# A change to a kernel

A Trainium2 kernel in Tile. Each change is traced through the code before it is run; then its result is given, and at the end why.

## The inputs

From the reference program:

~~~python
kernel_name = 'mk_adaln_d1_jaxref_r8_a389e4'
~~~

The reference program's inputs, by name, type and shape:

~~~text
L0_attn_x: float32 [16, 512, 128]
L0_attn_wq: float32 [128, 128]
L0_attn_bq: float32 [128]
L0_attn_wk: float32 [128, 128]
L0_attn_bk: float32 [128]
L0_attn_wv: float32 [128, 128]
L0_attn_bv: float32 [128]
L0_attn_wo: float32 [128, 128]
L0_attn_bo: float32 [128]
L0_ffn_gate_w: float32 [8, 128]
L0_ffn_w1: float32 [8, 128, 128]
L0_ffn_w2: float32 [8, 128, 128]
L0_ffn_w3: float32 [8, 128, 128]
L0_ffn_w1s: float32 [1, 128, 128]
L0_ffn_w2s: float32 [1, 128, 128]
L0_ffn_w3s: float32 [1, 128, 128]
L0_c: float32 [16, 128]
L0_wmod: float32 [128, 768]
~~~

## The kernel

This version passes the check below.

~~~python
import math
from contextlib import ExitStack
import numpy as np
import concourse.bass as bass
import concourse.tile as tile
from concourse import mybir
from concourse._compat import with_exitstack
F32 = mybir.dt.float32
BF16 = mybir.dt.bfloat16
I32 = mybir.dt.int32
AF = mybir.ActivationFunctionType
ALU = mybir.AluOpType
AX = mybir.AxisListType
PSUM = bass.MemoryType.PSUM
DRAM = bass.MemoryType.DRAM
P = 128
B, S, D = 16, 512, 128
H, DH, WINDOW = 16, 8, 32
E = 8
NT = S // P
QB = 64
NB = S // QB
QM = 32
KM = QM + 2 * WINDOW
U = 128
NU = S // U
G, J = 4, 4
SP = S + 2 * WINDOW
EPS = 1e-5
SCALE = DH ** -0.5
NEG = -1e30
GROUPS = (3, 3, 3, 3, 2)
SORTED = sum(GROUPS)
MAX_T = 4 * max(GROUPS)
QUAD = 4
def quads_of(nb):
    return -(-(2 * nb * NT + E - 1) // QUAD)
MAX_R = QUAD * quads_of(max(GROUPS))
@with_exitstack
def adaln_block(ctx: ExitStack, tc: tile.TileContext, x, wq, bq, wk, bk, wv, bv, wo, bo,
                gate_w, w1, w2, w3, w1s, w2s, w3s, c, wmod, k_wide, k_onehot, out):
    nc = tc.nc
    const = ctx.enter_context(tc.tile_pool(name="const", bufs=1))
    dram = ctx.enter_context(tc.tile_pool(name="dram", bufs=1, space=DRAM))
    x_p = ctx.enter_context(tc.tile_pool(name="x", bufs=6))
    wk_p = ctx.enter_context(tc.tile_pool(name="wk", bufs=3))
    def mm(o, lhsT, rhs, start=True, stop=True):
        nc.tensor.matmul(o, lhsT, rhs, start=start, stop=stop)
    small = const.tile([27, D], F32, name="small")
    nc.scalar.dma_start(out=small[0:16, :], in_=c)
    setup = ctx.enter_context(tc.tile_pool(name="setup", bufs=1))
    wmod_sb = wk_p.tile([P, QUAD, 3 * D], F32, tag="wg", name="wmod_sb", bufs=3).rearrange("p k c -> p (k c)")[:, 0 : 6 * D]
    nc.scalar.dma_start(out=wmod_sb, in_=wmod)
    n_first = 140
    wide_1 = const.tile([P, n_first], F32, name="wide_1")
    nc.sync.dma_start(out=wide_1, in_=k_wide[:, 0:n_first])
    ident = wide_1[:, 0:128]
    rank = wide_1[:, 128:136]
    head_of_row = wide_1[:, 136:140]
    xs = {}
    def load_x(b):
        if b < B:
            xs[b] = x_p.tile([P, NT, D], F32, tag="x", name=f"x{b}")
            nc.sync.dma_start(out=xs[b], in_=x[b].rearrange("(t p) d -> p t d", p=P))
    load_x(0)
    w_in_all = wk_p.tile([P, QUAD, D], F32, tag="xg", name="w_in", bufs=3)
    w_in = [w_in_all[:, n, :] for n in range(4)]
    nc.scalar.dma_start(out=w_in[0], in_=wq)
    nc.sync.dma_start(out=w_in[1], in_=wk)
    for n, v in enumerate((bq, bk)):
        nc.scalar.dma_start(out=small[24 + n : 25 + n, :], in_=v.unsqueeze(0))
    nc.sync.dma_start(out=small[16:24, :], in_=gate_w)
    nc.sync.dma_start(
        out=small[26:27, :].rearrange("o (n g c) -> o n g c", n=2, g=G),
        in_=bv.unsqueeze(0).rearrange("o (g n c) -> o n g c", n=2, g=G),
    )
    nc.sync.dma_start(out=w_in[2], in_=wv)
    packed = const.tile([P, k_onehot.shape[1]], BF16, name="packed")
    nc.sync.dma_start(out=packed, in_=k_onehot)
    ident_bf = packed[:, 0:128]
    query_of = packed[:, 128:256]
    band_m = packed[:, 256 : 256 + 3 * 4 * KM].rearrange("p (v i k) -> p v i k", v=3, i=4)
    n0 = 256 + 12 * KM
    band_w = packed[:, n0 : n0 + 2 * P].rearrange("p (h k) -> p h k", h=2)
    n0 += 2 * P
    add_w = packed[:, n0 : n0 + 3 * P].rearrange("p (v k) -> p v k", v=3)
    n0 += 3 * P
    pieces_0 = packed[:, n0 : n0 + 512]
    n0 += 512
    before = packed[:, n0 : n0 + P]
    n0 += P
    ones = packed[:, n0 : n0 + P]
    n0 += P
    onehot = packed[0 : 3 * E, n0 : n0 + E * P].rearrange("p (e k) -> p e k", e=E)
    load_x(1)
    wide_2 = const.tile([P, k_wide.shape[1] - n_first], F32, name="wide_2")
    nc.sync.dma_start(out=wide_2, in_=k_wide[:, n_first:])
    upto = wide_2[:, 0:64].rearrange("p (e k) -> p e k", e=E)
    count = wide_2[:, 64:192]
    full = wide_2[:, 192:208]
    load_x(2)
    nc.sync.dma_start(out=w_in[3], in_=wo)
    bo_rows = setup.tile([B, D], F32, name="bo_rows")
    nc.sync.dma_start(out=bo_rows, in_=bo.unsqueeze(0).to_broadcast([B, D]))
    ws_sb = const.tile([P, 3, D], F32, name="ws_sb")
    w1s_sb, w3s_sb, w2s_sb = (ws_sb[:, n, :] for n in range(3))
    experts = dram.tile([E, P, 3 * D], F32, name="experts")
    apart = const.tile([1, 1], F32, name="apart")
    zero = const.tile([P, D], F32, name="zero")
    neg_half = const.tile([P, NT], F32, name="neg_half")
    NPC = 5
    pieces_of = [const.tile([P, 4, G, 32], BF16, name=f"pieces{n}") for n in range(NPC)]
    NVO = 3
    v_own_of = [const.tile([P, 2, 4 * 8 * 32 + 16], F32, name=f"v_own{n}") for n in range(NVO)]
    smallT = const.tile([P, 27], F32, name="smallT")
    modT = const.tile([P, 6, B], F32, name="modT")
    wT = [const.tile([P, D], F32, name=f"wT{n}") for n in range(4)]
    wqT, wkT, wvT, woT = wT
    gate_wT = smallT[:, 16:24]
    bq_c, bk_c = (smallT[:, 24 + n : 25 + n] for n in range(2))
    mod_rows = dram.tile([B, 5, D], F32, name="mod_rows")
    def mod(m, b):
        return modT[:, m, b : b + 1]
    def rows_of(b, m0, m1, t):
        nc.sync.dma_start(
            out=t, in_=mod_rows[b : b + 1, m0:m1, :].rearrange("b m d -> b (m d)").to_broadcast([P, (m1 - m0) * D])
        )
    first_of = [sum(GROUPS[:g]) for g in range(len(GROUPS))] + list(range(SORTED, B))
    group_of = [g for g, nb in enumerate((*GROUPS, *[1] * (B - SORTED))) for _ in range(nb)]
    scores = [const.tile([P, nb * NT, E], F32, name=f"scores{g}") for g, nb in enumerate(GROUPS)]
    scores += [const.tile([P, NT, E], F32, name=f"scores_all{b}") for b in range(SORTED, B)]
    table = [dram.tile([MAX_R * P, D], F32, name=f"table{n}") for n in range(2)]
    result = [dram.tile([quads_of(nb) * QUAD * P, D], F32, name=f"result{g}") for g, nb in enumerate(GROUPS)]
    with ExitStack() as c1:
        act = c1.enter_context(tc.tile_pool(name="act", bufs=2))
        tiny = c1.enter_context(tc.tile_pool(name="tiny", bufs=4))
        ps_s = c1.enter_context(tc.tile_pool(name="ps_s", bufs=3, space=PSUM))
        ps_m = c1.enter_context(tc.tile_pool(name="ps_m", bufs=2, space=PSUM))
        def misc(name):
            return ps_m.tile([P, 512], F32, tag="m", name=name)
        def moments(b, name):
            stats = tiny.tile([P, NT, 6], F32, tag="stats", name=f"stats_{name}")
            mv = tiny.tile([P, NT, 2], F32, tag="mv", name=f"mv_{name}")
            for t in range(NT):
                nc.vector.bn_stats(stats[:, t, :], xs[b][:, t, :])
            for t in range(NT):
                nc.vector.bn_aggr(mv[:, t, :], stats[:, t, :])
            veps = tiny.tile([P, NT], F32, tag="veps", name=f"veps_{name}")
            rstd = tiny.tile([P, NT], F32, tag="rstd", name=f"rstd_{name}")
            shift = tiny.tile([P, NT], F32, tag="shift", name=f"shift_{name}")
            nc.gpsimd.tensor_scalar_add(veps, mv[:, :, 1], EPS)
            nc.gpsimd.tensor_tensor(rstd, veps, neg_half, ALU.pow)
            nc.gpsimd.tensor_scalar_mul(shift, mv[:, :, 0], -1.0)
            nc.gpsimd.tensor_tensor(shift, shift, rstd, ALU.mult)
            return rstd, shift
        def normalized(b, name, rstd, shift):
            xn = wk_p.tile([P, NT, D], F32, tag="xn", name=f"xn_{name}", bufs=1)
            for t in range(NT):
                nc.scalar.activation(
                    xn[:, t, :], xs[b][:, t, :], AF.Identity, bias=shift[:, t : t + 1], scale=rstd[:, t : t + 1]
                )
            return xn
        def transposed_to(ps, src):
            for t in range(NT):
                nc.tensor.transpose(ps[:, t * P : (t + 1) * P], src[:, t, :], ident)
        def padded(tag, b):
            t = act.tile([P, SP], F32, tag=tag, name=f"{tag}_{b}")
            nc.gpsimd.memset(t[:, 0:WINDOW], 0.0)
            nc.gpsimd.memset(t[:, SP - WINDOW : SP], 0.0)
            return t
        def turned_once(n, w):
            ps = misc(f"w_{n}")
            nc.tensor.transpose(ps[:, 0:D], w, ident)
            nc.vector.tensor_copy(wT[n], ps[:, 0:D])
        def modulated(m0, m1):
            ps = misc(f"mod_{m0}")
            for m in range(m0, m1):
                mm(ps[:, (m - m0) * B : (m - m0 + 1) * B], wmod_sb[:, m * D : (m + 1) * D], smallT[:, 0:B])
            nc.vector.tensor_copy(modT[:, m0:m1, :].rearrange("p m b -> p (m b)"), ps[:, 0 : (m1 - m0) * B])
        def before_first():
            half = setup.tile([B, D], F32, name="half")
            nc.scalar.activation(half, small[0:16, :], AF.Tanh, scale=0.5)
            turned_once(0, w_in[0])
            turned_once(1, w_in[1])
            nc.vector.scalar_tensor_tensor(half, half, 1.0, small[0:16, :], ALU.add, ALU.mult)
            nc.vector.tensor_scalar_mul(small[0:16, :], half, 0.5)
            ps = misc("small")
            nc.tensor.transpose(ps[:, 0:27], small, ident[0:27, 0:27])
            nc.vector.tensor_copy(smallT, ps[:, 0:27])
            modulated(0, 2)
            nc.vector.tensor_scalar_add(modT[:, 1, :], modT[:, 1, :], 1.0)
            turned_once(2, w_in[2])
        def zero_but_ones(t):
            nc.gpsimd.memset(t, 0.0)
            nc.gpsimd.memset(
                t[:, :, 0 : 4 * 8 * 32].rearrange("p s (m c) -> p s m c", c=32)[:, :, :, DH : DH + 1], 1.0
            )
        def operands():
            for t in v_own_of[:2]:
                zero_but_ones(t)
            for t in pieces_of[:2]:
                nc.gpsimd.tensor_copy(t.rearrange("p i g r -> p (i g r)"), pieces_0)
        def more_operands():
            for t in pieces_of[2:]:
                nc.gpsimd.tensor_copy(t.rearrange("p i g r -> p (i g r)"), pieces_0)
            zero_but_ones(v_own_of[2])
            nc.gpsimd.memset(zero, 0.0)
        def gate(t, shape, name):
            mag = setup.tile(shape, F32, name=f"mag_{name}")
            nc.vector.scalar_tensor_tensor(mag, t, -1.0, t, ALU.mult, ALU.max)
            nc.vector.tensor_scalar_max(mag, mag, 0.25)
            sign = setup.tile(shape, F32, name=f"sign_{name}")
            nc.vector.tensor_scalar(sign, t, 0.0, 2.0, ALU.is_ge, ALU.mult)
            nc.vector.scalar_tensor_tensor(t, sign, -1.0, mag, ALU.add, ALU.mult)
        def before_second():
            for n, w in enumerate((w1s, w3s, w2s)):
                nc.sync.dma_start(out=ws_sb[:, n, :], in_=w[0])
            ps = misc("rows")
            mm(ps[0:B, :], smallT[:, 0:B], wmod_sb[:, 2 * D : 6 * D])
            rows = wk_p.tile([P, QUAD, 3 * D], F32, tag="wg", name="setup_rows", bufs=3).rearrange("p k c -> p (k c)")[0:B, 0 : 5 * D]
            rows = rows.rearrange("b (m d) -> b m d", d=D)
            nc.vector.tensor_copy(rows[:, 0, :], ps[0:B, 0:D])
            nc.vector.tensor_copy(rows[:, 2:5, :].rearrange("p m d -> p (m d)"), ps[0:B, D : 4 * D])
            nc.vector.tensor_scalar_add(rows[:, 3, :], rows[:, 3, :], 1.0)
            for m in (0, 4):
                gate(rows[:, m, :], [B, D], f"rows{m}")
            yield
            wo_pairs = wk_p.tile([P, QUAD, D], F32, tag="xg", name="wo_pairs", bufs=3)[:, 0, :]
            nc.vector.tensor_copy(
                wo_pairs.rearrange("p (n g c) -> p n g c", n=2, g=G),
                w_in[3].rearrange("p (g n c) -> p n g c", n=2, g=G),
            )
            turned_once(3, wo_pairs)
            bv_c = setup.tile([P, B], F32, name="bv_c")
            nc.vector.tensor_copy(bv_c, smallT[:, 26:27].to_broadcast([P, B]))
            ps = misc("bo")
            mm(ps[0:B, 0:D], bv_c, wT[3])
            nc.vector.tensor_tensor(rows[:, 1, :], ps[0:B, 0:D], bo_rows, ALU.add)
            nc.vector.tensor_tensor(rows[:, 1, :], rows[:, 1, :], rows[:, 0, :], ALU.mult)
            nc.sync.dma_start(out=mod_rows[:, :, :], in_=rows)
            yield
            modulated(5, 6)
            gate(modT[:, 5, :], [P, B], "cols")
        def experts_and_zeros():
            for n, w in enumerate((w1, w3, w2)):
                nc.sync.dma_start(out=experts[:, :, n * D : (n + 1) * D], in_=w)
                yield
            for t in table:
                for n in range(0, MAX_R, 8):
                    nc.sync.dma_start(
                        out=t.rearrange("(r p) d -> p r d", p=P)[:, n : n + 8, :],
                        in_=zero.unsqueeze(1).to_broadcast([P, 8, D]),
                    )
                    yield
        class Batch:
            pass
        def project(b):
            m = made[b] = Batch()
            stat = moments(b, f"a{b}")
            yield
            xn = normalized(b, f"a{b}", *stat)
            yield
            m.hT = hT = padded("hT", b)
            ps = misc(f"xnT_{b}")
            transposed_to(ps, xn)
            nc.scalar.activation(hT[:, WINDOW : WINDOW + S], ps, AF.Identity, bias=mod(0, b), scale=mod(1, b))
            yield
            ps = misc(f"q_{b}")
            mm(ps, wqT, hT[:, WINDOW : WINDOW + S])
            qT = wk_p.tile([P, S], F32, tag="qT", name=f"qT_{b}", bufs=1)
            nc.scalar.activation(qT, ps, AF.Identity, bias=bq_c)
            m.q_own = act.tile([P, S // QM, J, QM], F32, tag="q_own", name=f"q_own_{b}")
            def separate(j):
                scaled = nc.vector.tensor_scalar_mul if b == 0 and j % 2 else nc.scalar.mul
                scaled(m.q_own[:, :, j, :], qT.rearrange("p (i q) -> p i q", q=QM), head_of_row[:, j : j + 1])
            yield
            separate(0)
            separate(1)
            yield
            ps = misc(f"k_{b}")
            mm(ps, wkT, hT[:, WINDOW : WINDOW + S])
            m.kT = kT = padded("kT", b)
            nc.scalar.activation(kT[:, WINDOW : WINDOW + S], ps, AF.Identity, bias=bk_c)
            separate(2)
            separate(3)
        def project_v(b):
            m = made[b]
            hT = m.hT
            m.v_own = []
            for half in range(2):
                ps = misc(f"v_{b}_{half}")
                for n in range(4):
                    i = half * 4 + n
                    mm(ps[:, n * D : (n + 1) * D], hT[:, i * QB : i * QB + P], wvT)
                t = v_own_of[(2 * b + half) % NVO]
                nc.scalar.copy(
                    t[:, :, 0 : 4 * 8 * 32].rearrange("p s (m c) -> p m s c", c=32)[:, :, :, 0:DH],
                    ps.rearrange("p (m s c) -> p m s c", s=2, c=DH),
                )
                m.v_own += [(t.rearrange("p s c -> p (s c)"), 8 * n) for n in range(4)]
                yield
        def edge(u):
            return 0 if u == 0 else 2 if u == NU - 1 else 1
        spare = []
        def score_banks(name):
            t = [ps_s.tile([P, 2, 512], F32, tag="s", name=f"{name}_{n}") for n in range(2)]
            return t, [t[g // 2][:, g % 2, :] for g in range(G)]
        def row_max(b, u, kT, q_own):
            neg = tiny.tile([P, 4, G], F32, tag="neg", name=f"neg_{b}_{u}")
            tiles, bank = score_banks(f"s_{b}_{u}")
            spare.append(tiles[1])
            for g in range(G):
                r = slice(32 * g, 32 * g + 32)
                mm(bank[g][:, 0 : 4 * KM], query_of[r], band_m[r, edge(u)].rearrange("p i k -> p (i k)"),
                   stop=False)
            for i in range(4):
                n = 4 * u + i
                for g in range(G):
                    r = slice(32 * g, 32 * g + 32)
                    mm(bank[g][:, i * KM : (i + 1) * KM], q_own[r, n].rearrange("p j q -> p (j q)"),
                       kT[r, n * QM : n * QM + KM], start=False, stop=i == 3)
            for n in range(2):
                nc.vector.tensor_reduce(
                    neg[:, :, 2 * n : 2 * n + 2].rearrange("p i g -> p g i"),
                    tiles[n][:, :, 0 : 4 * KM].rearrange("p g (i k) -> p g i k", i=4),
                    AX.X, ALU.max, negate=True,
                )
            pieces = pieces_of[(b * NU + u) % NPC]
            for n in range(3):
                nc.gpsimd.tensor_copy(pieces[:, :, :, n], neg)
                if n < 2:
                    nc.gpsimd.tensor_tensor(neg, neg, pieces[:, :, :, n], ALU.subtract)
            return pieces
        def shifts(b, u, pieces):
            ps = misc(f"neg_{b}_{u}")
            for i in range(4):
                mm(ps[:, i * P : (i + 1) * P], pieces[:, i].rearrange("p g r -> p (g r)"), ident_bf)
            sh = wk_p.tile([P, 512], BF16, tag="sh", name=f"sh_{b}_{u}")
            nc.scalar.copy(sh, ps)
            return sh
        def weights(b, u, kT, q_own, sh):
            tiles, bank = score_banks(f"t_{b}_{u}")
            rows = [slice(32 * g, 32 * g + 32) for g in range(G)]
            for h in range(2):
                for g in range(G):
                    mm(bank[g].rearrange("p (a h c) -> p a h c", a=2, h=2)[:, :, h, :],
                       band_w[rows[g], h, :], query_of[rows[g]].unsqueeze(1).to_broadcast([32, 2, P]),
                       start=h == 0, stop=False)
            for a in range(2):
                for g in range(G):
                    k0 = (2 * u + a) * QB
                    mm(bank[g][:, a * 256 : (a + 1) * 256], kT[rows[g], k0 : k0 + P],
                       q_own[rows[g], 4 * u + 2 * a : 4 * u + 2 * a + 2].rearrange("p h j q -> p (h j q)"),
                       start=False, stop=False)
            for g in range(G):
                mm(bank[g], add_w[rows[g], edge(u), :], sh[rows[g]], start=False)
            w = wk_p.tile([P, G, 512], F32, tag="w", name=f"w_{b}_{u}", bufs=2)
            def exp(n):
                nc.scalar.activation(w[:, 2 * n : 2 * n + 2, :], tiles[n], AF.Exp, scale=SCALE)
            exp(0)
            return w, lambda: exp(1)
        def average(b, u, w, v_own):
            t = spare.pop() if spare else ps_s.tile([P, 2, 512], F32, tag="s", name=f"o_{b}_{u}")
            spare.clear()
            w = w.rearrange("p g (a h j q) -> p g a h j q", a=2, h=2, j=J)
            for a in range(2):
                c = slice(4 * KM + a * QB, 4 * KM + (a + 1) * QB)
                v, m0 = v_own[2 * u + a]
                for s in range(2):
                    for n in range(2):
                        for g in range(G):
                            k0 = s * 4 * 8 * 32 + (m0 + 2 * g + n) * 32
                            mm(t[32 * g : 32 * g + 32, n, c], v[:, k0 : k0 + 32], w[:, g, a, :, 2 * n + s, :],
                               start=s == 0, stop=s == 1)
            raw = wk_p.tile([P, 2, U], F32, tag="raw", name=f"raw_{b}_{u}", bufs=2)
            nc.scalar.copy(raw, t[:, :, 4 * KM : 4 * KM + U])
            return raw
        def divide(b, u, raw, o):
            ps = misc(f"raw_{b}_{u}")
            for n in range(2):
                nc.tensor.transpose(ps[:, n * P : (n + 1) * P], raw[:, n, :], ident)
            both = ps[:, 0 : 2 * P].rearrange("p (k c) -> p k c", c=16)
            rec = tiny.tile([P, H], F32, tag="rec", name=f"rec_{b}_{u}", bufs=2)
            nc.vector.reciprocal(rec, both[:, :, DH])
            nc.vector.tensor_tensor(
                o[:, u, :].rearrange("p (k c) -> p k c", c=DH), both[:, :, 0:DH],
                rec.unsqueeze(2).to_broadcast([P, H, DH]), ALU.mult,
            )
        def load_rows(b):
            m = made[b]
            m.rows = wk_p.tile([P, 5, D], F32, tag="mb", name=f"mb_{b}", bufs=2)
            rows_of(b, 0, 5, m.rows.rearrange("p m d -> p (m d)"))
        def prepare(b):
            m = made[b]
            m.woT = wk_p.tile([P, D], F32, tag="wog", name=f"wog_{b}", bufs=2)
            nc.gpsimd.tensor_tensor(m.woT, woT, m.rows[:, 0, :], ALU.mult)
            nc.gpsimd.tensor_tensor(xs[b], xs[b], m.rows[:, 1, :].unsqueeze(1).to_broadcast([P, NT, D]), ALU.add)
        def finish(b):
            m = made[b]
            mb = m.rows[:, 2:5, :]
            ps = misc(f"oT_{b}")
            transposed_to(ps, m.o)
            oT = wk_p.tile([P, S], F32, tag="oT", name=f"oT_{b}", bufs=1)
            nc.scalar.copy(oT, ps)
            yield
            ps = misc(f"y_{b}")
            for t in range(NT):
                mm(ps[:, t * D : (t + 1) * D], oT[:, t * P : (t + 1) * P], m.woT)
            flat = xs[b].rearrange("p t d -> p (t d)")
            nc.vector.tensor_tensor(flat, ps, flat, ALU.add)
            stat = moments(b, f"f{b}")
            yield
            xn = normalized(b, f"f{b}", *stat)
            yield
            h2 = h2_of[b] = wk_p.tile([P, NT, D], F32, tag="h2", name=f"h2_{b}", bufs=4)
            for m, op in ((1, ALU.mult), (0, ALU.add)):
                nc.vector.tensor_tensor(h2, xn if m else h2, mb[:, m, :].unsqueeze(1).to_broadcast([P, NT, D]), op)
            yield
            ps = misc(f"h2T_{b}")
            transposed_to(ps, h2)
            h2T = h2T_of[b] = wk_p.tile([P, S], F32, tag="h2T", name=f"h2T_{b}", bufs=2)
            nc.scalar.copy(h2T, ps)
            yield
            ps = misc(f"lg_{b}")
            for t in range(NT):
                mm(ps[:, t * E : (t + 1) * E], h2T[:, t * P : (t + 1) * P], gate_wT)
            n = b - first_of[group_of[b]]
            nc.scalar.copy(
                scores[group_of[b]][:, n * NT : (n + 1) * NT, :].rearrange("p t e -> p (t e)"),
                ps[:, 0 : NT * E],
            )
            if b >= SORTED:
                routes[group_of[b]] = scores_of(b)
                return
            yield
            h = gated(f"sh_{b}", lambda o, w: mm(o, w, h2T), w1s_sb, w3s_sb)
            yield
            ps = misc(f"ys_{b}")
            for t in range(NT):
                mm(ps[:, t * D : (t + 1) * D], h[:, t * P : (t + 1) * P], w2s_sb)
            y = wk_p.tile([P, S], F32, tag="y", name=f"ysg_{b}", bufs=2)
            nc.vector.tensor_tensor(
                y.rearrange("p (t d) -> p t d", d=D), ps.rearrange("p (t d) -> p t d", d=D),
                mb[:, 2, :].unsqueeze(1).to_broadcast([P, NT, D]), ALU.mult,
            )
            nc.vector.tensor_tensor(flat, flat, y, ALU.add)
            nc.sync.dma_start(out=out[b].rearrange("(t p) d -> p t d", p=P), in_=xs[b])
            yield
        h2_of, h2T_of = {}, {}
        def gated(name, both, w_silu, w_mul):
            t = ps_s.tile([P, 2, 512], F32, tag="s", name=f"uv_{name}")
            both(t[:, 0, :], w_silu)
            both(t[:, 1, :], w_mul)
            a = wk_p.tile([P, 512], F32, tag="g", name=f"g_{name}", bufs=2)
            nc.scalar.activation(a, t[:, 0, :], AF.Tanh, scale=0.5)
            nc.vector.scalar_tensor_tensor(a, a, 1.0, t[:, 0, :], ALU.add, ALU.mult)
            h = wk_p.tile([P, 512], F32, tag="h", name=f"h_{name}", bufs=2)
            nc.vector.scalar_tensor_tensor(h, a, 0.5, t[:, 1, :], ALU.mult, ALU.mult)
            return h
        def choices(new, sc, n, top, one):
            def bc(t):
                return t.unsqueeze(2).to_broadcast([P, n, E])
            def best(p, k):
                m = top[:, k, :]
                nc.vector.tensor_reduce(m, p, AX.X, ALU.max)
                eq = new("r_eq", ["n", E])
                nc.vector.tensor_tensor(eq, p, bc(m), ALU.is_equal)
                nc.vector.tensor_tensor(eq, eq, rank.unsqueeze(1).to_broadcast([P, n, E]), ALU.mult)
                first = new("r_first", ["n"])
                nc.vector.tensor_reduce(first, eq, AX.X, ALU.max)
                one.append(new(f"r_one{k}", ["n", E]))
                nc.vector.tensor_tensor(one[k], eq, bc(first), ALU.is_equal)
            m = new("r_m", ["n"])
            nc.vector.tensor_reduce(m, sc, AX.X, ALU.max)
            nc.vector.tensor_tensor(sc, sc, bc(m), ALU.subtract)
            yield
            nc.scalar.activation(sc, sc, AF.Exp)
            yield
            tot = new("r_tot", ["n"])
            nc.vector.tensor_reduce(tot, sc, AX.X, ALU.add)
            nc.vector.reciprocal(tot, tot)
            nc.vector.tensor_tensor(sc, sc, bc(tot), ALU.mult)
            best(sc, 0)
            yield
            rest = new("r_rest", ["n", E])
            nc.vector.scalar_tensor_tensor(rest, one[0], -2.0, sc, ALU.mult, ALU.add)
            best(rest, 1)
        def maker(n, nr, g):
            def new(tag, shape, dtype=F32, bufs=1):
                most = math.prod({"n": MAX_T, "r": MAX_R}.get(k, k) for k in shape)
                shape = [{"n": n, "r": nr}.get(k, k) for k in shape]
                t = tiny.tile([P, most], dtype, tag=tag, name=f"{tag}_{g}", bufs=bufs)[:, 0 : math.prod(shape)]
                if len(shape) == 1:
                    return t
                names = "abc"[: len(shape)]
                return t.rearrange(
                    f"p ({' '.join(names)}) -> p {' '.join(names)}", **{x: k for x, k in zip(names[1:], shape[1:])}
                )
            return new
        scores_T = {}
        def scores_of(b):
            sc = scores[group_of[b]]
            new = maker(NT, 1, group_of[b])
            one = []
            yield from choices(new, sc, NT, new("r_top", [2, "n"]), one)
            nc.vector.tensor_tensor(one[0], one[0], one[1], ALU.add)
            nc.vector.tensor_tensor(sc, sc, one[0], ALU.mult)
            p = tiny.tile([P, NT, 3, E], BF16, tag="r_pieces", name=f"r_pieces_{b}", bufs=2)
            for k in range(3):
                nc.vector.tensor_copy(p[:, :, k, :], sc)
                if k < 2:
                    nc.vector.tensor_tensor(sc, sc, p[:, :, k, :], ALU.subtract)
            yield
            ps = misc(f"scT_{b}")
            for t in range(NT):
                mm(ps[0 : 3 * E, t * P : (t + 1) * P], p[:, t].rearrange("p k e -> p (k e)"), ident_bf)
            sT = tiny.tile([3 * E, S], BF16, tag="scT", name=f"scT_{b}", bufs=2)
            nc.scalar.copy(sT, ps[0 : 3 * E, :])
            yield
            scores_T[b] = sT
        def route(g):
            nb, b0 = GROUPS[g], first_of[g]
            n, nr, n_e = nb * NT, quads_of(nb) * QUAD, 4 * nb
            sc = scores[g]
            new = maker(n, nr, g)
            r = sorts[g] = Batch()
            r.top = new("r_top", [2, "n"])
            one = []
            yield from choices(new, sc, n, r.top, one)
            mk = new("r_mk", ["n", E], BF16)
            nc.vector.tensor_tensor(mk, one[0], one[1], ALU.add)
            cnt = new("r_cnt", [E])
            nc.vector.tensor_reduce(cnt, mk.rearrange("p n e -> p e n"), AX.X, ALU.add)
            cnt_b = new("r_cntb", [E], BF16)
            nc.vector.tensor_copy(cnt_b, cnt)
            yield
            yield
            ps = misc(f"rk_{g}")
            mm(ps[:, 0 : n * E], before, mk.rearrange("p n e -> p (n e)"), stop=n == 1)
            for k in range(1, n):
                mm(ps[:, k * E : n * E], ones, mk[:, 0 : n - k].rearrange("p n e -> p (n e)"), start=False, stop=k == n - 1)
            mm(ps[:, 256 : 256 + E], ones, cnt_b)
            cmp_ = new("r_cmp", [E, 16])[:, :, 0:n_e]
            nc.vector.tensor_tensor(
                cmp_, ps[:, 256 : 256 + E].unsqueeze(2).to_broadcast([P, E, n_e]),
                full[:, 0:n_e].unsqueeze(1).to_broadcast([P, E, n_e]), ALU.is_gt,
            )
            tiles = new("r_tiles", [E])
            nc.vector.tensor_reduce(tiles, cmp_, AX.X, ALU.add)
            sq = new("r_sq", [E, E])
            nc.vector.tensor_tensor(sq, upto, tiles.unsqueeze(1).to_broadcast([P, E, E]), ALU.mult)
            ends = new("r_ends", [E])
            nc.vector.tensor_reduce(ends, sq, AX.X, ALU.add)
            start = new("r_start", [E])
            nc.vector.tensor_tensor(start, ends, tiles, ALU.subtract)
            slot = new("r_slot", ["n", E])
            nc.vector.scalar_tensor_tensor(
                slot, start.unsqueeze(1).to_broadcast([P, n, E]), float(P),
                ps[:, 0 : n * E].rearrange("p (n e) -> p n e", e=E), ALU.mult, ALU.add,
            )
            yield
            pos = new("r_pos", [2, "n"])
            for k in range(2):
                nc.vector.tensor_tensor(one[k], one[k], slot, ALU.mult)
                nc.vector.tensor_reduce(pos[:, k, :], one[k], AX.X, ALU.add)
            r.pos = new("r_posi", [2, "n"], I32, bufs=3)
            nc.vector.tensor_copy(r.pos, pos)
            past = new("r_past", ["r", E - 1])
            nc.vector.tensor_tensor(
                past, ends[:, 0 : E - 1].unsqueeze(1).to_broadcast([P, nr, E - 1]),
                count[:, 0:nr].unsqueeze(2).to_broadcast([P, nr, E - 1]), ALU.is_le,
            )
            expert = new("r_expert", ["r"])
            nc.vector.tensor_reduce(expert, past, AX.X, ALU.add)
            r.expert = new("r_experti", ["r"], I32, bufs=3)
            nc.vector.tensor_copy(r.expert, expert)
            scatters.append(scatter(g))
            yield
        def scatter(g):
            r = sorts[g]
            r.stored = []
            for b in range(first_of[g], first_of[g] + GROUPS[g]):
                n0 = (b - first_of[g]) * NT
                for k in range(2):
                    rows = None
                    for t in range(NT):
                        while t % 2 == 0 and not two_free():
                            yield
                        if rows is None:
                            rows = wk_p.tile([P, NT, D], F32, tag="rows", name=f"rows_{b}_{k}", bufs=2)
                            nc.gpsimd.tensor_tensor(
                                rows, h2_of[b], r.top[:, k, n0 : n0 + NT].unsqueeze(2).to_broadcast([P, NT, D]),
                                ALU.mult,
                            )
                        nc.gpsimd.memset(apart, 0.0)
                        stored = nc.gpsimd.indirect_dma_start(
                            out=table[g % 2][:, :],
                            out_offset=bass.IndirectOffsetOnAxis(ap=r.pos[:, k, n0 + t : n0 + t + 1], axis=0),
                            in_=rows[:, t, :], in_offset=None,
                        ).ins
                        tc.declare_no_dep(stored, group=f"stored{g}", reason="other rows")
                        tc.add_to_no_dep_group(f"stored{g}", stored)
                        r.stored.append(stored)
            yield
        sorts, scatters = {}, []
        n_places, window = [0], []
        def two_free():
            if not window:
                return False
            raw = window.pop()
            if raw is not None:
                nc.gpsimd.tensor_copy(apart, raw[0:1, 0, 0:1])
            return True
        def fetch_rows(g, q):
            r = sorts[g]
            x = wk_p.tile([P, QUAD, D], F32, tag="xg", name=f"xg_{g}_{q}", bufs=3)
            load = nc.sync.dma_start(
                out=x, in_=table[g % 2].rearrange("(t p) d -> p t d", p=P)[:, q * QUAD : (q + 1) * QUAD, :]
            ).ins
            for stored in r.stored:
                tc.add_manual_dep(
                    load, stored.name,
                    mybir.DependencyInfo(mybir.DependencyClass.Sync, mybir.DependencyReason.DATA), reason="rows",
                )
            return x
        def fetch_weights(g, q):
            w = wk_p.tile([P, QUAD, 3 * D], F32, tag="wg", name=f"wg_{g}_{q}", bufs=3)
            for k in range(QUAD):
                s = q * QUAD + k
                e = nc.sync.value_load(sorts[g].expert[0:1, s : s + 1], min_val=0, max_val=E - 1)
                nc.sync.dma_start(out=w[:, k, :], in_=experts[bass.ds(e, 1)].rearrange("e p c -> p (e c)"))
            return w
        def turned(g, q, x):
            ps = misc(f"xT_{g}_{q}")
            transposed_to(ps, x)
            xT = wk_p.tile([P, 512], F32, tag="xT", name=f"xT_{g}_{q}", bufs=2)
            nc.scalar.copy(xT, ps)
            return xT
        def hidden(g, q, xT, w):
            def both(o, n):
                for k in range(QUAD):
                    mm(o[:, k * P : (k + 1) * P], w[:, k, n * D : (n + 1) * D], xT[:, k * P : (k + 1) * P])
            return gated(f"{g}_{q}", both, 0, 1)
        def outcome(g, q, h, w):
            ps = misc(f"ye_{g}_{q}")
            for k in range(QUAD):
                mm(ps[:, k * D : (k + 1) * D], h[:, k * P : (k + 1) * P], w[:, k, 2 * D : 3 * D])
            y = wk_p.tile([P, QUAD, D], F32, tag="ye", name=f"ye_{g}_{q}", bufs=2)
            nc.scalar.copy(y.rearrange("p k d -> p (k d)"), ps)
            nc.scalar.dma_start(
                out=result[g].rearrange("(t p) d -> p t d", p=P)[:, q * QUAD : (q + 1) * QUAD, :], in_=y
            )
        def combined(g, b):
            r = sorts[g]
            ys = []
            for k in range(2):
                y = None
                for t in range(NT):
                    while t % 2 == 0 and not two_free():
                        yield
                    if y is None:
                        y = wk_p.tile([P, NT, D], F32, tag="yg", name=f"yg_{b}_{k}", bufs=4)
                    s = (b - first_of[g]) * NT + t
                    nc.gpsimd.indirect_dma_start(
                        out=y[:, t, :], out_offset=None, in_=result[g][:, :],
                        in_offset=bass.IndirectOffsetOnAxis(ap=r.pos[:, k, s : s + 1], axis=0),
                    )
                ys.append(y)
            gb = wk_p.tile([P, D], F32, tag="gb", name=f"gb_{b}", bufs=2)
            rows_of(b, 4, 5, gb)
            xb = wk_p.tile([P, NT, D], F32, tag="xb", name=f"xb_{b}", bufs=2)
            x_dram = out[b].rearrange("(t p) d -> p t d", p=P)
            nc.sync.dma_start(out=xb, in_=x_dram)
            yield
            yield
            yield
            nc.vector.tensor_tensor(ys[0], ys[0], ys[1], ALU.add)
            nc.vector.tensor_tensor(ys[0], ys[0], gb.unsqueeze(1).to_broadcast([P, NT, D]), ALU.mult)
            nc.vector.tensor_tensor(xb, ys[0], xb, ALU.add)
            yield
            yield
            nc.sync.dma_start(out=x_dram, in_=xb)
        def combine(g):
            active, todo, n = [], list(range(first_of[g], first_of[g] + GROUPS[g])), 0
            while active or todo:
                if todo and n % 4 == 0:
                    active.append(combined(g, todo.pop(0)))
                n += 1
                active = [a for a in active if next(a, 0) is None]
                yield
        def scaled(b, e):
            if e == E:
                return h2T_of[b]
            ps = misc(f"b_{b}_{e}")
            mm(ps, onehot[:, e, :], scores_T[b])
            xe = wk_p.tile([P, S], F32, tag="rows", name=f"xe_{b}_{e}", bufs=2)
            nc.vector.tensor_tensor(xe, ps, h2T_of[b], ALU.mult)
            return xe
        def matrices(e):
            if e == E:
                return w1s_sb, w3s_sb, w2s_sb
            return [every[e // 4][:, e % 4, n * D : (n + 1) * D] for n in range(3)]
        def load_every(n):
            w = wk_p.tile([P, G, 512], F32, tag="w", name=f"every{n}", bufs=2)
            nc.sync.dma_start(out=w[:, :, 0 : 3 * D], in_=experts[4 * n : 4 * n + 4].rearrange("e p c -> p e c"))
            every.append(w)
        def added(b, e, h):
            mm(sums[b % 2], matrices(e)[2], h, start=e == E, stop=e == E - 1)
        def stored(b):
            y = wk_p.tile([P, S], F32, tag="y", name=f"ya_{b}", bufs=2)
            nc.scalar.mul(y, sums[b % 2], mod(5, b))
            yield
            ps = misc(f"yaT_{b}")
            for t in range(NT):
                nc.tensor.transpose(ps[:, t * P : (t + 1) * P], y[:, t * P : (t + 1) * P], ident)
            flat = xs[b].rearrange("p t d -> p (t d)")
            nc.vector.tensor_tensor(flat, ps, flat, ALU.add)
            nc.sync.dma_start(out=out[b].rearrange("(t p) d -> p t d", p=P), in_=xs[b])
        every, sums = [], []
        FETCH = 2
        stream = [(g, q) for g, nb in enumerate(GROUPS) for q in range(quads_of(nb))]
        fetched, in_a, in_b, combines = [], [], [], []
        n_fetched, n_done, n_sorted = [0], [0], [0]
        def fetch_some():
            while n_fetched[0] < len(stream) and len(fetched) < FETCH:
                g, q = stream[n_fetched[0]]
                if g >= n_sorted[0]:
                    return
                fetched.append((g, q, fetch_rows(g, q), fetch_weights(g, q), n_places[0]))
                n_fetched[0] += 1
        def beat_c():
            if in_b and n_places[0] - in_b[0][4] >= 3:
                g, q, h, w, _ = in_b.pop(0)
                outcome(g, q, h, w)
                n_done[0] += 1
                if q == quads_of(GROUPS[g]) - 1:
                    combines.append(combine(g))
        def beat_b():
            if in_a and n_places[0] - in_a[0][4] >= 3:
                g, q, xT, w, _ = in_a.pop(0)
                in_b.append((g, q, hidden(g, q, xT, w), w, n_places[0]))
        def beat_a():
            if fetched and n_places[0] - fetched[0][4] >= 6:
                g, q, x, w, _ = fetched.pop(0)
                in_a.append((g, q, turned(g, q, x), w, n_places[0]))
        def combining():
            while combines:
                if next(combines[0], 0) is None:
                    return
                combines.pop(0)
        def routing():
            for g, r in list(routes.items()):
                if next(r, 0) is None and g < len(GROUPS):
                    return
        def scattering():
            if scatters and next(scatters[0], 0) is not None:
                scatters.pop(0)
                n_sorted[0] += 1
        raw_of = []
        AHEAD = 3
        steps = [(b, u) for b in range(B) for u in range(NU)]
        made, maxima = {}, {}
        projects, values, finishes, routes = {}, {}, {}, {}
        def projecting(b):
            if b < B:
                if b not in projects:
                    projects[b] = project(b)
                    values[b] = project_v(b)
                next(projects[b], None)
        def projecting_v(b):
            if b < B:
                next(values[b], None)
        def finishing(b):
            if 0 <= b < B and b in finishes:
                next(finishes[b], None)
        def finished(b):
            if 0 <= b < SORTED and group_of[b] not in routes and b == first_of[group_of[b]] + GROUPS[group_of[b]] - 1:
                routes[group_of[b]] = route(group_of[b])
        places = {
            (0, 0): [lambda b: load_x(b + 3), lambda b: projecting(b + 2), lambda b: late(beat_c, b)],
            (0, 1): [lambda b: finishing(b - 2), lambda b: late(beat_b, b)],
            (0, 2): [lambda b: finishing(b - 1), lambda b: late(beat_a, b), lambda b: combining()],
            (0, 3): [lambda b: finishing(b - 2), lambda b: projecting(b + 2), lambda b: combining()],
            (1, 0): [lambda b: beat_c(), lambda b: finishing(b - 1), lambda b: projecting_v(b + 1)],
            (1, 1): [lambda b: beat_b(), lambda b: combining()],
            (1, 2): [lambda b: beat_a(), lambda b: projecting(b + 2)],
            (1, 3): [lambda b: finishing(b - 1), lambda b: combining()],
            (2, 0): [lambda b: beat_c(), lambda b: finishing(b - 1)],
            (2, 1): [lambda b: beat_b(), lambda b: combining()],
            (2, 2): [lambda b: beat_a(), lambda b: finishing(b - 1)],
            (2, 3): [lambda b: load_rows(b), lambda b: projecting(b + 2), lambda b: finishing(b - 1),
                     lambda b: combining()],
            (3, 0): [lambda b: beat_c(), lambda b: projecting_v(b + 1), lambda b: finished(b - 1),
                     lambda b: projecting(b + 2)],
            (3, 1): [lambda b: beat_b(), lambda b: prepare(b), lambda b: combining()],
            (3, 2): [lambda b: beat_a(), lambda b: projecting(b + 2)],
            (3, 3): [lambda b: combining()],
        }
        def late(beat, b):
            if b >= B - 3:
                beat()
        def between(b, u, n):
            for f in places.get((u, n), []):
                f(b)
            if n < 3 or b == B - 1:
                routing()
            if n == 0 and raw_of:
                window[:] = [None, None, raw_of[-1]]
                scattering()
                combining()
                window.clear()
            n_places[0] += 1
            fetch_some()
        def look_ahead(n):
            if n < len(steps):
                b, u = steps[n]
                maxima[b, u] = row_max(b, u, made[b].kT, made[b].q_own)
        def transposed(n):
            if n < len(steps):
                maxima[steps[n]] = shifts(*steps[n], maxima[steps[n]])
        def divided(step, raw):
            b, u = step[0:2]
            divide(b, u, raw, made[b].o)
            if u == NU - 1:
                finishes[b] = finish(b)
        with tc.manual_schedule():
            nc.gpsimd.memset(neg_half, -0.5)
            projecting(0)
            before_first()
            operands()
            for _ in range(5):
                projecting(0)
            look_ahead(0)
            projecting(1)
            projecting_v(0)
            projecting_v(0)
            look_ahead(1)
            projecting(1)
            more_operands()
            transposed(0)
            projecting(1)
            look_ahead(2)
            projecting(1)
            once = before_second()
            copies = experts_and_zeros()
            spare.clear()
            pending = None
            for n, (b, u) in enumerate(steps):
                m = made[b]
                if u == 0:
                    m.o = act.tile([P, NT, D], F32, tag="o", name=f"o_{b}")
                w, other_half = weights(b, u, m.kT, m.q_own, maxima.pop((b, u)))
                if pending is not None:
                    raw = average(*pending)
                    raw_of[:] = [raw]
                other_half()
                transposed(n + 1)
                between(b, u, 0)
                if pending is not None:
                    divided(pending, raw)
                if n == 0:
                    projecting(1)
                between(b, u, 1)
                if n == 0:
                    projecting(1)
                look_ahead(n + AHEAD)
                between(b, u, 2)
                if n < 3:
                    next(once, None)
                next(copies, None)
                between(b, u, 3)
                pending = (b, u, w, m.v_own)
            beat_c()
            beat_b()
            divided(pending, average(*pending))
            for n in range(2):
                load_every(n)
            units = [(b, e) for b in range(SORTED, B) for e in (E, *range(E))]
            t = ps_s.tile([P, 2, 512], F32, tag="s", name="sums")
            sums += [t[:, n, :] for n in range(2)]
            x_next = h_last = None
            stores = []
            def tick():
                for b in range(B - 3, B):
                    finishing(b)
                routing()
                window[:] = [None, None]
                scattering()
                combining()
                window.clear()
                n_places[0] += 2
                fetch_some()
            while units or x_next or h_last or stores or len(stream) > n_done[0] or combines:
                tick()
                beat_a()
                stores = [r for r in stores if next(r, 0) is None]
                x_now, x_next = x_next, None
                if units and units[0][0] in h2T_of and (units[0][1] == E or units[0][0] in scores_T):
                    x_next = (*units[0], scaled(*units.pop(0)))
                beat_b()
                h_now = None
                if x_now:
                    b, e, xe = x_now
                    h_now = b, e, gated(f"all_{b}_{e}", lambda o, n: mm(o, matrices(e)[n], xe), 0, 1)
                tick()
                beat_c()
                if h_last:
                    added(*h_last)
                    if h_last[1] == E - 1:
                        stores.append(stored(h_last[0]))
                h_last = h_now
            assert n_done[0] == len(stream) and not combines
def _constants():
    import ml_dtypes
    p = np.arange(P)
    head_of_row = (p[:, None] % 32) // DH == np.arange(J)
    rank = np.broadcast_to(8.0 - np.arange(E), (P, E))
    wide = np.concatenate(
        [
            np.eye(P),
            rank,
            head_of_row,
            np.broadcast_to(np.tril(np.ones((E, E))).reshape(1, -1), (P, E * E)),
            np.broadcast_to(np.arange(P), (P, P)),
            np.broadcast_to(np.arange(16) * P, (P, 16)),
        ],
        1,
    ).astype(np.float32)
    query_of = p[:, None] % 32 == p % 32
    q, k = p[:, None] % 32, np.arange(KM)
    near = (k >= q) & (k <= q + 2 * WINDOW)
    band_m = np.broadcast_to(near[:, None, None, :], (P, 3, 4, KM)).copy()
    band_m[:, 0, 0] &= k >= WINDOW
    band_m[:, 2, 3] &= k < QM + WINDOW
    q, k = np.arange(QB)[:, None], p
    near = (k >= q) & (k <= q + 2 * WINDOW)
    band_w = np.tile(np.where(near, 0.0, NEG).reshape(2, 32, P).transpose(1, 0, 2), (G, 1, 1))
    add_w = np.zeros((G, 32, 3, P))
    add_w[:, 0:3] = 1.0
    add_w[:, 3, 0] = np.where(k < WINDOW, NEG, 0.0)
    add_w[:, 4, 2] = np.where(k >= P - WINDOW, NEG, 0.0)
    pieces_0 = np.zeros((P, 4, G, 32))
    pieces_0[:, 0:2, :, 3] = 1.0
    pieces_0[:, 2:4, :, 4] = 1.0
    onehot = np.zeros((P, E, P))
    onehot[: 3 * E] = np.tile(np.eye(E), (3, 1))[:, :, None]
    packed = np.concatenate(
        [
            np.eye(P),
            query_of,
            np.where(band_m, 0.0, NEG).reshape(P, -1),
            band_w.reshape(P, -1),
            add_w.reshape(P, -1),
            pieces_0.reshape(P, -1),
            np.triu(np.ones((P, P)), 1),
            np.ones((P, P)),
            onehot.reshape(P, -1),
        ],
        1,
    ).astype(ml_dtypes.bfloat16)
    return np.ascontiguousarray(wide), np.ascontiguousarray(packed)
_INS = ["L0_attn_x", "L0_attn_wq", "L0_attn_bq", "L0_attn_wk", "L0_attn_bk", "L0_attn_wv",
        "L0_attn_bv", "L0_attn_wo", "L0_attn_bo", "L0_ffn_gate_w", "L0_ffn_w1", "L0_ffn_w2",
        "L0_ffn_w3", "L0_ffn_w1s", "L0_ffn_w2s", "L0_ffn_w3s", "L0_c", "L0_wmod"]
def kernel(**inputs):
    import concourse.bacc as _bacc
    from concourse.bass_utils import run_bass_kernel_spmd as _run
    nc = _bacc.Bacc("TRN2", target_bir_lowering=False, num_devices=1)
    arrays, args = {}, []
    given = [(n, inputs[n]) for n in _INS]
    given += zip(("k_wide", "k_onehot"), _constants())
    for name, a in given:
        a = np.ascontiguousarray(a)
        arrays[f"in_{name}_dram"] = a
        args.append(
            nc.dram_tensor(f"in_{name}_dram", a.shape, mybir.dt.from_np(a.dtype), kind="ExternalInput").ap()
        )
    args.append(nc.dram_tensor("out_0_dram", (B, S, D), F32, kind="ExternalOutput").ap())
    with tile.TileContext(nc) as tc:
        adaln_block(tc, *args)
    r = _run(nc, [arrays], core_ids=[0])
    return r.results[0]["out_0_dram"]
~~~

## The check

Each version is built for the chip and then run in the instruction-level simulator with its race detector on. The run must end, and the outputs must be finite and agree with the reference within bounds. A version can fail by a data race, a semaphore race, a deadlock, NaN or inf, wrong values, a read of memory that it has not written, or a refusal by the build. The simulator fills memory that was never written with NaN and refuses most reads of bytes that still belong to an earlier tile. Tile gives a tile its slot at its first write; tiles of one tag take their slots in the order in which the code first writes them, while other ready work may be reordered; a deadlock over slots is found when the kernel is built.

## Change 1, to the kernel above

~~~diff
--- before.py
+++ after.py
@@ -563,7 +563,7 @@
             for k in range(2):
                 nc.vector.tensor_tensor(one[k], one[k], slot, ALU.mult)
                 nc.vector.tensor_reduce(pos[:, k, :], one[k], AX.X, ALU.add)
-            r.pos = new("r_posi", [2, "n"], I32, bufs=3)
+            r.pos = new("r_posi", [2, "n"], I32, bufs=5)
             nc.vector.tensor_copy(r.pos, pos)
             past = new("r_past", ["r", E - 1])
             nc.vector.tensor_tensor(
@@ -579,28 +579,32 @@
         def scatter(g):
             r = sorts[g]
             r.stored = []
-            for b in range(first_of[g], first_of[g] + GROUPS[g]):
+            def scaled_rows(b, k):
+                rows = wk_p.tile([P, NT, D], F32, tag="rows", name=f"rows_{b}_{k}", bufs=2)
                 n0 = (b - first_of[g]) * NT
-                for k in range(2):
-                    rows = None
-                    for t in range(NT):
-                        while t % 2 == 0 and not two_free():
-                            yield
-                        if rows is None:
-                            rows = wk_p.tile([P, NT, D], F32, tag="rows", name=f"rows_{b}_{k}", bufs=2)
-                            nc.gpsimd.tensor_tensor(
-                                rows, h2_of[b], r.top[:, k, n0 : n0 + NT].unsqueeze(2).to_broadcast([P, NT, D]),
-                                ALU.mult,
-                            )
-                        nc.gpsimd.memset(apart, 0.0)
-                        stored = nc.gpsimd.indirect_dma_start(
-                            out=table[g % 2][:, :],
-                            out_offset=bass.IndirectOffsetOnAxis(ap=r.pos[:, k, n0 + t : n0 + t + 1], axis=0),
-                            in_=rows[:, t, :], in_offset=None,
-                        ).ins
-                        tc.declare_no_dep(stored, group=f"stored{g}", reason="other rows")
-                        tc.add_to_no_dep_group(f"stored{g}", stored)
-                        r.stored.append(stored)
+                nc.vector.tensor_tensor(
+                    rows, h2_of[b], r.top[:, k, n0 : n0 + NT].unsqueeze(2).to_broadcast([P, NT, D]), ALU.mult
+                )
+                return rows
+            todo = [(b, k) for b in range(first_of[g], first_of[g] + GROUPS[g]) for k in range(2)]
+            ahead = scaled_rows(*todo[0])
+            yield
+            for i, (b, k) in enumerate(todo):
+                rows, n0 = ahead, (b - first_of[g]) * NT
+                for t in range(NT):
+                    while t % 2 == 0 and not two_free():
+                        yield
+                    nc.gpsimd.memset(apart, 0.0)
+                    stored = nc.gpsimd.indirect_dma_start(
+                        out=table[g % 2][:, :],
+                        out_offset=bass.IndirectOffsetOnAxis(ap=r.pos[:, k, n0 + t : n0 + t + 1], axis=0),
+                        in_=rows[:, t, :], in_offset=None,
+                    ).ins
+                    tc.declare_no_dep(stored, group=f"stored{g}", reason="other rows")
+                    tc.add_to_no_dep_group(f"stored{g}", stored)
+                    r.stored.append(stored)
+                if i + 1 < len(todo):
+                    ahead = scaled_rows(*todo[i + 1])
             yield
         sorts, scatters = {}, []
         n_places, window = [0], []
@@ -805,7 +809,7 @@
             if n < 3 or b == B - 1:
                 routing()
             if n == 0 and raw_of:
-                window[:] = [None, None, raw_of[-1]]
+                window[:] = [None, raw_of[-1]]
                 scattering()
                 combining()
                 window.clear()
@@ -853,8 +857,8 @@
                 if pending is not None:
                     raw = average(*pending)
                     raw_of[:] = [raw]
+                transposed(n + 1)
                 other_half()
-                transposed(n + 1)
                 between(b, u, 0)
                 if pending is not None:
                     divided(pending, raw)
~~~

### Trace

1. Hunks in order.
 - `r_posi` goes from `bufs=3` to `bufs=5`: int32, at most 24 elements per partition, so two more small slots.
 - `scatter` now scales rows on VectorE in `scaled_rows`, one (b, k) ahead of the DMAs that store them. It touches tag `rows` (2 slots), `h2_of[b]` (tag `h2`, 4 slots), `r.top` (tag `r_top`), `table[g % 2]` and `apart`. A `yield` follows the first `scaled_rows`.
 - `window` at n == 0 shrinks from three entries to two.
 - `transposed(n + 1)` moves ahead of `other_half()`. It touches tags `m` and `sh` and the order of ScalarE work.

2. `r_posi` space. Two slots of at most 96 bytes of payload are added per partition. Growth is small. The tiles are read later by `combined`, and more slots only lengthen their life. Closed.

3. Legality of the moved multiply. `nc.vector.tensor_tensor(rows, h2_of[b], r.top[...]...)` has SBUF float32 inputs starting at partition 0, with the same shapes as before. The Trainium skill says that a VectorE instruction with two SBUF inputs should start them in the same quadrant, and both start in quadrant 0. `rows` is written whole before `in_=rows[:, t, :]` reads it, under the name `ahead` and then `rows`. Closed.

4. Are two `rows` slots enough? `ahead = scaled_rows(*todo[i + 1])` is emitted after the four DMAs of item i. Item i+1 takes the slot of item i-1, whose DMAs are already written. At most two tiles are live. `scaled(b, e)` uses the same tag only in the tail, once per unit, and each `xe` is read by the next `gated`. No circle arises here.

5. ScalarE order. `shifts` does four matmuls into a `misc` bank, then `nc.scalar.copy(sh, ps)`. It needs `pieces`, written by GpSimd for a step looked ahead earlier, and nothing from `exp(1)`. `exp(1)` reads `tiles[1]`, already complete. `average(*pending)` uses the previous step's `w`. The swap creates no dependency loop.

6. Pace of `scatter`. `two_free` pops one entry, and each (b, k) needs two, at t = 0 and t = 2. A group of three batches has 12 requests. Before, three entries per place meant 4 places; now two entries mean 6 places, after one place spent on the first `yield`. A slower scatter reads `h2_of` and `r.top` later, so each ring must be checked against its next writer.

7. First trip, g = 0. `finished(2)` creates the route at (3, 3, n=0). `routing()` runs at n = 0, 1, 2. The seventh advance, at (4, 1, 0), appends the scatter, which starts at the same place with rows(0,0). The scaling of rows(0,1), (1,0), (1,1), (2,0) and (2,1) follows at (4,2), (4,3), (5,0), (5,1) and (5,2). `finish(4)` writes h2 on its fourth advance, at (5, 2, 0), over h2 of batch 0, last read at (4,2). `h2_5` comes at (6,2). The `h2` ring holds.

8. `r_top` for a middle trip. `new` defaults to `bufs=1`, and `r.top = new("r_top", [2, "n"])` passes none, so every group shares one slot. Route 1 starts at (6, 3, 0) and `best(sc, 0)` first writes its `top` at (6, 3, 2). Group 0's last reader was at (5, 2). Group 3 scales its last rows at (14, 2), and route 4 writes `top` at (14, 3, 2). Both hold.

9. Table reuse. Scatter 0 ends at (6, 0), and its 8 quads pass at three `beat_a` per batch, about three batches. Scatter 2, writing the same table, starts at (10, 1). The fetches precede it. No overwrite is visible.

10. Last trip, g = 4 (batches 12 and 13). `finished(13)` creates the route at (14, 3, 0). Advances: 1 to 3 at (14, 3, 0..2), 4 at (15, 0, 0), 5 at (15, 0, 1), 6 at (15, 0, 2). Advance 7 falls at (15, 0, 3), since `n < 3 or b == B - 1` also lets n = 3 through. It appends scatter 4.
 - (15,1,0): rows(12,0), yield.
 - (15,2,0): DMAs of (12,0), then rows(12,1).
 - (15,3,0): DMAs of (12,1), then rows(13,0).
 - First `tick()` after the steps: DMAs of (13,0), then rows(13,1), the last read of `r.top`.

11. Who next writes `r_top`? `scores_of(14)` calls `new("r_top", [2, "n"])`. `finish(14)` advances at (15, 0,2), (1,0), (1,3), (2,0), (2,2) and (2,3). The sixth sets `routes[group_of[b]] = scores_of(b)`. `routing()` in that same place makes advance 1 (max, subtract); (15,3,0) gives the exp; (15,3,1) gives `best(sc, 0)`, whose `nc.vector.tensor_reduce(m, p, AX.X, ALU.max)` is the first write of the new `r_top`.

12. So at (15, 3, 1) the new tile wants the only slot, while group 4's `r.top` still has a reader in the first tick, `scaled_rows(13, 1)`. The slot is released only after all accessors of the old tile. That reader sits later on VectorE, the engine whose write is waiting.

13. Did the old code have this? Scatter 4 used three entries per place: (12,0) and half of (12,1) at (15,1); the rest of (12,1) and (13,0) at (15,2); and at (15,3,0) the multiply for (13,1). Its last `r.top` read came at (15,3,0), one place ahead of the write at (15,3,1). The old margin was a single place; the slower window and the added `yield` use it up.

14. Could the late multiply be moved ahead? Its own inputs and its `rows` slot come free without the new `r_top`, so a free reordering could save it. The loop is inside `with tc.manual_schedule()`, whose rule is not printed; its name points to the written order. In that order VectorE waits for an instruction behind itself. Stale data is not the outcome, because the slot wait blocks the write.

15. Weighing. The operands, `rows`, `h2`, `table` and the ScalarE swap close. The fault met first is the single `r_top` slot at (15, 3, 1), certain under written order. The forecast is a slot deadlock found when the kernel is built; the remaining doubt is reordering by the scheduler.

Verdict before the run: it deadlocks (chance of passing: 10 in 100).

### Result

The version deadlocked.

~~~text
DeadlockException: Deadlock detected!
Tile wg_3_3_11742 (needed by I-11752, InstDMACopy from kernel.py::635) is waiting for a slot of tag 'wg' of pool 'wk' (bufs=3); all of that tag's slots are held by wg_3_0_11137, wg_3_1_11180, wg_3_2_11547.
Tile r_top_5_11596 (needed by I-11707, InstTensorReduce from kernel.py::465) is waiting for a slot of tag 'r_top' of pool 'tiny' (bufs=1); all of that tag's slots are held by r_top_4_10961.
If the tiles on a line above must be live at the same time, raise bufs= for their tag or give some of them another tag.
  line 983, in kernel: with tile.TileContext(nc) as tc:
~~~

## Trying a fix

Step 12 found it: `r_top_5`, batch 14's top, waits at I-11707 for the `bufs=1` slot that `r_top_4` keeps until the tail's `scaled_rows(13, 1)`. A second slot, requested at both `r_top` calls, lets both live; `wg_3_3` likely stalls only as a consequence.

~~~diff
--- before.py
+++ after.py
@@ -503,5 +503,5 @@
             new = maker(NT, 1, group_of[b])
             one = []
-            yield from choices(new, sc, NT, new("r_top", [2, "n"]), one)
+            yield from choices(new, sc, NT, new("r_top", [2, "n"], bufs=2), one)
             nc.vector.tensor_tensor(one[0], one[0], one[1], ALU.add)
             nc.vector.tensor_tensor(sc, sc, one[0], ALU.mult)
@@ -525,5 +525,5 @@
             new = maker(n, nr, g)
             r = sorts[g] = Batch()
-            r.top = new("r_top", [2, "n"])
+            r.top = new("r_top", [2, "n"], bufs=2)
             one = []
             yield from choices(new, sc, n, r.top, one)
~~~

Batch 14 can write its maxima beside group 4's. Batch 15 writes only after `scaled_rows(13, 1)` in the first tick, so two slots suffice. The cost is 96 payload bytes per partition. Quad 3_0's outcome follows the steps without needing the blocked `wg_3_3` load, so that wait should clear. Some doubt remains over SBUF space and over the delayed gathers sharing `yg` and `xb` in the tail. Chance of passing: 84 in 100.

The patched version passed the check.

The run confirms that a second `r_top` slot lets the build finish, and the `wg_3_3` wait went with it, as the try had called likely; the patched version was not run on a chip. The patch cures the fault and keeps the whole change, giving up only 96 payload bytes per partition. Another place to mend is `scatter`: scaling the last rows earlier would serve too, untested.

## Why change 1 failed

The deciding rule is that a tile's slot stays held until the last access, read or write, of that tile. It comes from the message and the stated Tile rules. Before the change only timing protected the single `r_top` slot: the multiply for (13,1) stood at (15,3,0), one place before the new first write. Recounted on paper (not run), with the one-ahead scaling kept, the added `yield` alone or the two-entry window alone would still put it there; both together pass the write.

On a chip. The build stops while the instructions are being ordered, so no program exists and nothing reaches a chip.

The trace in hindsight. Steps 10 to 13 decided it, and their places, yields and window entries recount the same. Step 4's "once per unit" overcounts, since `scaled` returns `h2T_of[b]` without a new tile when `e == E`; nothing turned on it. Step 14 rested on a guess, that `tc.manual_schedule()` keeps the written order, its rule not being printed; the result settles that no reordering moved the late multiply ahead. The trace did not foresee the `wg` line, and that wait cleared in the patched version, whose patch left the `wg` tag alone. It named no second fault, and the patched version showed none.

To carry over. When a change moves a tile's last use later, recount that use, for every group, against the first write of the later tile that needs its slot, given the number of slots of the tag and including writers in another path such as `scores_of`.
